# A change to a kernel

A Trainium2 kernel in raw Bass. Each change is traced through the code before it is run; then its result is given, and at the end why.

## The inputs

From the reference program:

~~~python
kernel_name = 'mk_adaln_ffn_d1_seqx_r4_7d5846'
~~~

The reference program's inputs, by name, type and shape:

~~~text
x: float32 [64, 64, 1024]
cond_128: float32 [64, 128]
L0_cond_W0: float32 [128, 128]
L0_cond_b0: float32 [128]
L0_cond_W1: float32 [128, 128]
L0_cond_b1: float32 [128]
L0_cond_W2: float32 [128, 8]
L0_cond_b2: float32 [8]
L0_cond_weight: float32 [8, 64, 64, 1]
L0_cond_bias_k: float32 [8, 64]
L0_ffn_weight: float32 [1024, 1024]
L0_ffn_bias: float32 [1024]
L0_ffn_lora_A: float32 [3, 16, 1024]
L0_ffn_lora_B: float32 [3, 1024, 16]
L0_ffn_lora_start_indices: int32 [4]
~~~

## The kernel

This version passes the check below. Parts that the changes do not touch are left out, as marked.

~~~python
from contextlib import ExitStack
import concourse.bass as bass
from concourse import mybir
BATCH = 64
CHAN = 64
HID = 1024
EMB = 128
NMIX = 8
NLORA = 3
RANK = 16
P = 128
SLOTS = P // CHAN
TILES = BATCH // SLOTS
PAIRS = TILES // 2
KC = HID // P
LR = NLORA * RANK
COLS = HID + LR
HK = KC // 2
HC = COLS // 2
PART = HC // 2
NPART = 2
XC = HK * P
A_AT = HC - LR
B11, B21, T2, T3, T1, B22, T4 = range(7)
NOPS = 7
OPS = ("P1", "P2", "P6", "P7", "P5", "P3", "P4")
LEFT = {"P1": "A11", "P2": "A12", "P6": "S2", "P7": "S3", "P5": "S1", "P3": "S4", "P4": "A22"}
RIGHT = {"P1": B11, "P2": B21, "P6": T2, "P7": T3, "P5": T1, "P3": B22, "P4": T4}
PLACE = {"A11": 0, "S1": 0, "A12": 1, "S4": 1, "S2": 2, "S3": 3, "A22": 4}
NPLACE = 5
PRODS = NPART * len(OPS)
SUMS = ("S1", "S3", "S2", "S4")
PLAIN_PAIRS = 2
FIRST_X = ((0, 0), (1, 0), (0, 1), (1, 1))
FIRST_PLACE = {(0, 0): 0, (0, 1): 1, (1, 1): 2, (1, 0): 3}
PLAIN = [[(i, j, n) for n in order for j in range(2) for i in range(2)] for order in ((0, 1), (1, 0))]
NPLAIN = len(PLAIN[0])
B_BLOCKS = [(0, 0), (1, 0), (0, 1), (1, 1)]
PIECE_KC = 2
PIECES = [(b, c) for b in B_BLOCKS for c in range(0, HK, PIECE_KC)]
QUADS = ("11", "21", "12", "22")
HALF = 512
NH = HID // HALF
HALVES = [slice(h * HALF, (h + 1) * HALF) for h in range(NH)]
WARM = (20, 5, 5, 15)
SR = SLOTS * RANK
GROUPS = 3
SLOT_ROWS = GROUPS * RANK
NCASE = NLORA + 1
MISC = GROUPS * SR
SUM_ROWS = GROUPS
BIAS = MISC + SLOTS * SUM_ROWS
UP_ROWS = BIAS + 2
TM_ROWS = BIAS - MISC
UP_DMAS = SLOTS * 2 + 1
UP_W = LR * HID // P
BIAS_W = HID // P
CASE_W = RANK * HID // P
CONST_PARTS = {"batch_of_row": TILES, "slots": GROUPS * SLOTS, "parity": SLOTS, "batches": BATCH, "low_rows": 1}
REP = P // NMIX
OSET = REP // SLOTS
OG = CHAN // OSET
COND_PARTS = {"cond": BATCH, "w0": P, "w1": P, "w2": NMIX, "b0": 1, "b1": 1}
WN = HID // P
WN_PLACES = 4
def adaln_ffn(nc, x, x_t, cond_pack, b2, mixw, bias_k, wa, up_b, b_rows, w_rows, a_rows, starts, consts, out):
# ... lines 67 to 69 left out
    ALU = mybir.AluOpType
    ACT = mybir.ActivationFunctionType
    AX_X = mybir.AxisListType.X
    up_dram = nc.dram_tensor("up_scratch", [NCASE, GROUPS, RANK * HID], F32, kind="Internal").ap()
    ws_dram = nc.dram_tensor("ws_scratch", [SUM_ROWS, NCASE, HID], F32, kind="Internal").ap()
    tm_dram = nc.dram_tensor("tm_scratch", [TM_ROWS, BATCH, CHAN], F32, kind="Internal").ap()
    mix_dram = nc.dram_tensor("mix_scratch", [TILES, P, CHAN], F32, kind="Internal").ap()
    bias_dram = nc.dram_tensor("bias_scratch", [2, HID], F32, kind="Internal").ap()
    ctx = ExitStack()
    with ctx:
        def sb(name, shape, dt=F32):
            return ctx.enter_context(nc.sbuf_tensor(name, shape, dt))
        def slab(name, size):
            sb(name, [P, size // 4])
            return nc.sbuf_base - size
        def at(name, shape, place, dt=F32):
            return nc.alloc_sbuf_tensor_at(name, shape, dt, offset=place)
        def ps(name, shape):
            return ctx.enter_context(nc.psum_tensor(name, shape, F32))
        def sem(name):
            return ctx.enter_context(nc.semaphore(name))
        wa_hi = sb("wa_hi", [P, NOPS, HK, HC], F32R)
        w_place = slab("w_slab", NOPS * HK * HC * 4)
        wa_lo = at("wa_lo", [P, NOPS, HK, HC], w_place, F32R)
        w_raw = at("w_raw", [P, NOPS, HK, HC], w_place)
        RAW = {(0, 0): T1, (1, 0): T4, (0, 1): T3, (1, 1): T2}
        HI = {(0, 0): B11, (1, 0): B21, (0, 1): T4, (1, 1): B22}
# ... lines 97 to 106 left out
        cond_part, pos = {}, 0
# ... lines 108 to 110 left out
        h1 = at("h1", [P, BATCH], u_place + 1344)
        h2 = at("h2", [P, BATCH], u_place + 1600)
# ... lines 113 to 116 left out
        bias_k_sb = at("bias_k_sb", [NMIX, CHAN], u_place + 3840)
        agg_b_hi = at("agg_b_hi", [BATCH, CHAN], u_place + 4096, F32R)
        agg_b_lo = at("agg_b_lo", [BATCH, CHAN], u_place + 4352)
# ... lines 120 to 148 left out
        b2_sb = sb("b2_sb", [BATCH, NMIX])
# ... lines 150 to 175 left out
        acc_a, acc_x = group_a[:, :, 0:PART], group_x[:, :, 0:PART]
        cond_ps = t_ps
# ... lines 178 to 186 left out
        w_in = [sem(f"w_in{n}") for n in range(len(PIECES))]
        wn_in = [sem(f"wn_in{n}") for n in range(WN_PLACES)]
        cond_in = sem("cond_in")
        b2_in = sem("b2_in")
        mixw_in = sem("mixw_in")
        bias_k_in = sem("bias_k_in")
# ... lines 193 to 213 left out
        h1_ready = sem("h1_ready")
        h2_summed = sem("h2_summed")
        h2_ready = sem("h2_ready")
        logits_summed = sem("logits_summed")
# ... lines 218 to 225 left out
        agg_b_summed = sem("agg_b_summed")
        agg_b_hi_ready = sem("agg_b_hi_ready")
        agg_b_lo_ready = sem("agg_b_lo_ready")
# ... lines 229 to 250 left out
        w_hi_ready = sem("w_hi_ready")
        w_lo_ready = sem("w_lo_ready")
# ... lines 253 to 282 left out
        LAST = PAIRS - 1
        def is_pair(q, n):
            return isinstance(q, int) and q == n
        def all_pairs(engine, body):
            body(PLAIN_PAIRS)
            with engine.Fori(PLAIN_PAIRS + 1, LAST) as q:
                body(q)
            body(LAST)
        def prod_by(q, name, part=NPART - 1):
            return q * PRODS + (OPS.index(name) * NPART + part + 1 - PLAIN_PAIRS * PRODS)
        def sum_by(q, name):
            return q * len(SUMS) + (SUMS.index(name) + 1 - PLAIN_PAIRS * len(SUMS))
        def split_by(q):
            return q - (PLAIN_PAIRS - 1)
        def plain_by(q, i, j, n):
            return q * NPLAIN + PLAIN[q].index((i, j, n)) + 1
        def tile_by(q, i):
            return q * 2 + (2 - i)
        def blk_by(q, i):
            return q * 2 + (i + 1)
        def half_by(q, i, h):
            return q * 4 + (2 * i + h + 1)
        quad_at = {"11": (0, 0), "12": (0, 1), "21": (1, 0), "22": (1, 1)}
        def quad(part, name):
            i, n = quad_at[name]
            return part[:, i, n * HC:(n + 1) * HC].rearrange("p (n c) -> p n c", n=NPART)
        def x_half(i, j):
            return raw[:, i, j * XC:(j + 1) * XC]
        def left_raw(name):
            return {"A11": x_half(0, 0), "A12": x_half(0, 1), "A22": x_half(1, 1), "S1": s1_raw[:],
                    "S3": x_half(1, 0), "S2": x_half(0, 0), "S4": x_half(0, 1)}[name]
        @block.sync
        def _(sp):
            def load_first(q, k):
                i, j = FIRST_X[k]
                sp.dma_start(x_half(i, j), x_t[q][:, i, j * XC:(j + 1) * XC]).then_inc(x_first_in[k], 16)
            def load_w(n):
                (j, half), c = PIECES[n]
                sp.dma_start(w_raw[:, RAW[j, half], c:c + PIECE_KC, :], wa[B_BLOCKS.index((j, half))][:, c:c + PIECE_KC, :]).then_inc(w_in[n], 16)
            def load_wn(n):
                place = n % WN_PLACES
                if n >= WN_PLACES:
                    sp.wait_ge(wn_summed, n - WN_PLACES + 1)
                if n == 0:
                    sp.dma_start(wn_sb[0:LR, 0, :], a_rows).then_inc(wn_in[0], 16)
                else:
                    sp.dma_start(wn_sb[:, place, :], w_rows[n - 1]).then_inc(wn_in[place], 16)
            def load_blk(j, i):
                for b in range(SLOTS):
                    own = slice(b * CHAN, (b + 1) * CHAN)
                    sp.dma_start(blk_f[own, i, own], mix_dram[j][own, :]).then_inc(blk_in[i], 16)
            def case_of(j, slot):
                return sp.value_load(case_i[0:1, bass.ds(j * SLOTS + slot, 1)], min_val=0, max_val=NCASE - 1)
            def fill_ranks(j, i, cases):
                for slot, case in enumerate(cases):
                    sp.dma_start(b_sel[slot * SLOT_ROWS:(slot + 1) * SLOT_ROWS, i, :].bitcast(F32),
                                 up_dram[bass.ds(case, 1), :, :].rearrange("c g (r o) -> (c g r) o", o=HID)).then_inc(up_in[i], 16)
                sp.dma_start(t_parts[MISC:BIAS, i, :].bitcast(F32),
                             tm_dram.rearrange("n b c -> n (b c)")[:, bass.ts(j, P)]).then_inc(up_in[i], 16)
            def fill_sums(i, cases):
                for slot, case in enumerate(cases):
                    lo = MISC + slot * SUM_ROWS
                    sp.dma_start(b_sel[lo:lo + SUM_ROWS, i, :].bitcast(F32),
                                 ws_dram[:, bass.ds(case, 1), :].rearrange("g c o -> (g c) o")).then_inc(up_in[i], 16)
            def load_x(j, i):
                sp.dma_start(xo[:, i, :], x[j]).then_inc(x_in[i], 16)
            def load_raw(q):
                sp.dma_start(x_half(0, 0), x_t[q][:, 0, 0:XC]).then_inc(raw_in, 16)
                sp.dma_start(raw[:, 1, :], x_t[q][:, 1, :]).then_inc(raw_in, 16)
            def load_raw12(q):
                sp.dma_start(x_half(0, 1), x_t[q][:, 0, XC:]).then_inc(raw12_in, 16)
            sp.dma_start(cond_all[:], cond_pack).then_inc(cond_in, 16)
            load_first(0, 0)
            load_w(0)
            load_w(1)
            load_first(0, 1)
            sp.dma_start(b2_sb[:], b2.to_broadcast([BATCH, NMIX])).then_inc(b2_in, 16)
            load_first(0, 2)
            load_first(0, 3)
            load_w(2)
            load_w(3)
            sp.dma_start(bias_k_sb[:], bias_k).then_inc(bias_k_in, 16)
            sp.dma_start(const_all[:], consts).then_inc(const_in, 16)
            sp.dma_start(starts_i[:], starts.to_broadcast([P, NLORA + 1])).then_inc(starts_in, 16)
            sp.dma_start(up_raw[:], up_b).then_inc(up_raw_in, 16)
            load_w(4)
            load_w(5)
            sp.wait_ge(mixw_cleared, 1)
            for b in range(SLOTS):
                sp.dma_start(mixw_sb[b * CHAN:(b + 1) * CHAN, :, b, :], mixw).then_inc(mixw_in, 16)
            load_w(6)
            load_w(7)
            load_wn(0)
            load_wn(1)
            for k in range(len(FIRST_X)):
                sp.wait_ge(x0_lo, k + 1)
                load_first(1, k)
            load_wn(2)
            sp.dma_start(b_cols[:], b_rows).then_inc(b_cols_in, 16)
            sp.wait_ge(up_hi_ready, 1)
            sp.wait_ge(up_lo_ready, 1)
# ... lines 384 to 388 left out
            for n, part in enumerate((up_hi, up_lo)):
                sp.dma_start(bias_dram[n, :].rearrange("(p f) -> p f", p=P), part[:, UP_W:].bitcast(F32)).then_inc(up_out, 16)
            load_wn(3)
            sp.wait_ge(ones_made, 1)
# ... lines 393 to 419 left out
            for g, part in enumerate((ws_hi, ws_hi, ws_lo)):
                sp.dma_start(ws_dram[g, :, :].rearrange("c (b o) -> (c b) o", o=P), part[:].bitcast(F32)).then_inc(ws_out, 16)
            for i in range(2):
                load_x(i, i)
# ... lines 424 to 426 left out
            def store(q, i):
                sp.wait_ge(half_added, half_by(q, i, 1))
                sp.dma_start(out[q * 2 + i], xo[:, i, :]).then_inc(stored[i], 16)
            def reload_blk(q):
                sp.wait_ge(t_mixed, q * 2)
                sp.wait_ge(blk_lo_ready, q * 2)
                for i in range(2):
                    load_blk(q * 2 + i, i)
            def refill(q, i):
                j = q * 2 + i
                cases = [case_of(j, slot) for slot in range(SLOTS)]
                sp.wait_ge(half_done, half_by(q - 1, i, 1))
                fill_ranks(j, i, cases)
                fill_sums(i, cases)
            def reload_x(q, i):
                sp.wait_ge(stored[i], q * 16)
                load_x(q * 2 + i, i)
            def first_tile(q):
                reload_blk(q)
                refill(q, 0)
                store(q - 1, 0)
                reload_x(q, 0)
            def second_tile(q):
                reload_x(q, 1)
                refill(q, 1)
            first_tile(1)
            def body(q):
                store(q - 2, 1)
                if not is_pair(q, LAST):
                    sp.wait_ge(xs_lo_ready["A22"], split_by(q))
                    load_raw(q + 1)
                second_tile(q - 1)
                if not is_pair(q, LAST):
                    sp.wait_ge(xs_lo_ready["S4"], split_by(q))
                    load_raw12(q + 1)
                first_tile(q)
# ... lines 463 to 473 left out
        def _(pool):
# ... lines 475 to 477 left out
            pool.affine_select(out=diag[:], in_=diag[:], compare_op=ALU.is_ge, fill=0.0, base=0,
                               pattern=[[-NMIX, REP]], channel_multiplier=1).then_inc(consts_begun, 1)
            pool.wait_ge(consts_begun, 2)
            pool.affine_select(out=diag[:], in_=diag[:], compare_op=ALU.is_ge, fill=0.0, base=NMIX - 1,
                               pattern=[[NMIX, REP]], channel_multiplier=-1).then_inc(diag_made, 1)
            pool.memset(ident[:], 0.0).then_inc(consts_begun, 1)
            pool.wait_ge(consts_begun, 3)
# ... lines 485 to 488 left out
        @block.scalar
        def _(act):
            def x_first_high(q, k):
                i, j = FIRST_X[k]
                act.wait_ge(x_first_in[k], (q + 1) * 16)
                if q > 0:
                    act.wait_ge(plain_done, max(plain_by(q - 1, i, j, n) for n in range(2)))
                act.activation(xs[:, FIRST_PLACE[i, j], 0, :], x_half(i, j), ACT.Copy).then_inc(x0_hi, 1)
            def w_high(n):
                b, c = PIECES[n]
                act.wait_ge(w_in[n], 16)
                act.activation(wa_hi[:, HI[b], c:c + PIECE_KC, :], w_raw[:, RAW[b], c:c + PIECE_KC, :], ACT.Copy).then_inc(w_hi_ready, 1)
            def t_op_high(k, made):
                act.wait_ge(w_sum_ready, made)
                act.activation(wa_hi[:, k, :, :], w_raw[:, k, :, :], ACT.Copy).then_inc(t_op_hi[k], 1)
            def left_high(q, name, free):
                if name in SUMS:
                    act.wait_ge(s_made, sum_by(q, name))
                elif name == "A12":
                    act.wait_ge(raw12_in, split_by(q) * 16)
                else:
                    act.wait_ge(raw_in, split_by(q) * 32)
                if free is not None:
                    act.wait_ge(prods, prod_by(*free))
                act.activation(xs[:, PLACE[name], 0, :], left_raw(name), ACT.Copy).then_inc(xs_hi_ready[name], 1)
            def left_high_first(name, i, j):
                act.wait_ge(plain_done, max(plain_by(PLAIN_PAIRS - 1, i, j, n) for n in range(2)))
                left_high(PLAIN_PAIRS, name, None)
            def z_high(name, source):
                act.activation(quad(z_hi, name), source, ACT.Copy).then_inc(z_hi_ready[name], 1)
            def copy_p1(q):
                act.wait_ge(prods, prod_by(q, "P1"))
                act.wait_ge(z_lo_ready["12"], q)
                act.wait_ge(p_ready[0], q)
                act.activation(u[:, 0, :, :], acc_a, ACT.Copy).then_inc(p1_copied, 1)
            def z11_high(q):
                act.wait_ge(c11_made, q)
                act.wait_ge(half_done, half_by(q - 1, 0, 1))
                z_high("11", u[:, 1, :, :])
            def z12_high(q):
                act.wait_ge(c12_made, q)
                act.wait_ge(half_done, half_by(q - 1, 0, 1))
                z_high("12", u[:, 0, :, :])
            def z22_high(q):
                act.wait_ge(c22_made, q)
                act.wait_ge(half_done, half_by(q - 1, 1, 1))
                z_high("22", c22_raw[:])
            def z21_high(q):
                act.wait_ge(c21_made, q * NPART)
                act.wait_ge(half_done, half_by(q - 1, 1, 1))
                z_high("21", u[:, 2, :, :])
            def blk_high(q, i):
                if not is_pair(q, 0):
                    act.wait_ge(half_done, half_by(q - 1, i, 1))
                act.wait_ge(blk_in[i], (q + 1) * 16 * SLOTS)
                act.activation(blk_hi[:, i, :], blk_f[:, i, :], ACT.Copy).then_inc(blk_hi_ready, 1)
            def t_high(q, i):
                act.wait_ge(t_mixed, tile_by(q, i))
                act.activation(t_parts[0:MISC, i, :], tile_ps[i][0:MISC, 0:P], ACT.Copy).then_inc(t_hi_ready, 1)
            def evict_mix(n):
                act.wait_ge(mix_summed, n + 1)
                lo = n * 2 * OSET
                act.activation(mix[:, :, lo:lo + 2 * OSET].rearrange("p t o -> p o t"),
                               mix_ps[n][:].rearrange("p (o t) -> p o t", t=TILES), ACT.Copy).then_inc(mix_ready, 1)
            def sum_wn(n):
                place = n % WN_PLACES
                act.wait_ge(wn_in[place], 16 * (n // WN_PLACES + 1))
                if n == 0:
                    act.activation(wn_sb[0:LR, 0, :], wn_sb[0:LR, 0, :], ACT.Copy, accum_out=a_sum[:, 0:1]).then_inc(wn_summed, 1)
                else:
                    act.activation(wn_sb[:, place, :], wn_sb[:, place, :], ACT.Copy, accum_out=ws_col[:, 0, n - 1:n]).then_inc(wn_summed, 1)
            def tm_rows():
                act.wait_ge(const_in, 16)
                act.wait_ge(agg_b_hi_ready, 1)
                act.wait_ge(agg_b_lo_ready, 1)
                for n in range(SLOTS):
                    own, pos = const["parity"][0:BATCH, n:n + 1], n * SUM_ROWS
                    act.activation(tm_sb[:, pos:pos + SUM_ROWS:2, :],
                                   agg_b_hi[:].bitcast(F32).unsqueeze(1).to_broadcast([BATCH, 2, CHAN]),
                                   ACT.Copy, scale=own).then_inc(tm_ready, 1)
                    act.activation(tm_sb[:, pos + 1, :], agg_b_lo[:], ACT.Copy, scale=own).then_inc(tm_ready, 1)
            def plain_high(name, group, done):
                act.wait_ge(plain_done, done)
                z_high(name, group)
            act.wait_ge(warm_ready, 1)
            act.activation(warm[:, 0:1], warm[:, 0:1], ACT.Gelu).then_inc(warmed, 1)
            act.wait_ge(h1_summed, 1)
            act.activation(h1[:], cond_ps[:, 0:BATCH], ACT.Gelu, bias=cond_part["b0"]).then_inc(h1_ready, 1)
            x_first_high(0, 0)
            act.wait_ge(h2_summed, 1)
            act.activation(h2[:], cond_ps[:, BATCH:2 * BATCH], ACT.Gelu, bias=cond_part["b1"]).then_inc(h2_ready, 1)
            w_high(0)
            w_high(1)
            x_first_high(0, 1)
            act.wait_ge(top_ready, 1)
            act.activation(expd[:], logits[:], ACT.Exp, bias=neg_top[:, 0:1],
                           accum_out=exp_sum[:, 0:1]).then_inc(exp_ready, 1)
            x_first_high(0, 2)
            x_first_high(0, 3)
            w_high(2)
            w_high(3)
            act.wait_ge(diag_ready, 1)
            act.activation(att_t[:], cond_ps[0:NMIX, 192:192 + BATCH], ACT.Copy).then_inc(att_t_ready, 1)
            act.wait_ge(up_raw_in, 16)
            act.activation(up_hi[:], up_raw[:], ACT.Copy).then_inc(up_hi_ready, 1)
            w_high(4)
            w_high(5)
            act.wait_ge(agg_b_summed, 1)
            act.activation(agg_b_hi[:], cond_ps[0:BATCH, 0:CHAN], ACT.Copy).then_inc(agg_b_hi_ready, 1)
            plain_high("11", acc_a, plain_by(0, 0, 1, 0))
            w_high(6)
            w_high(7)
            for n in range(3):
                evict_mix(n)
            plain_high("21", acc_x, plain_by(0, 1, 1, 0))
            evict_mix(3)
            for n in range(3):
                sum_wn(n)
            x_first_high(1, 0)
            t_op_high(T1, 1)
            sum_wn(3)
            plain_high("12", acc_a, plain_by(0, 0, 1, 1))
            x_first_high(1, 1)
            x_first_high(1, 2)
            sum_wn(4)
            plain_high("22", acc_x, plain_by(0, 1, 1, 1))
# ... lines 615 to 621 left out
            tm_rows()
            act.wait_ge(plain_done, plain_by(1, 1, 0, 1))
            t_op_high(T3, 2)
            sum_wn(5)
            t_op_high(T4, 4)
            act.wait_ge(tm_out, 16)
            act.wait_ge(plain_done, plain_by(1, 0, 1, 1))
            act.activation(u[:, 0, :, :], acc_a, ACT.Copy).then_inc(c12_made, 1)
            sum_wn(6)
            act.wait_ge(mix_out, 16)
            act.wait_ge(plain_done, plain_by(1, 1, 1, 1))
            act.activation(c22_raw[:], acc_x, ACT.Copy).then_inc(c22_made, 1)
            for n in range(7, WN + 1):
                sum_wn(n)
            left_high_first("A11", 0, 0)
            act.wait_ge(ws_turned, 1)
            act.activation(ws_hi[:], ws_ps, ACT.Copy).then_inc(ws_hi_ready, 1)
            left_high_first("S3", 1, 0)
            act.wait_ge(plain_done, plain_by(1, 0, 1, 0))
            act.activation(u[:, 1, :, :], acc_a, ACT.Copy).then_inc(c11_made, 1)
            left_high_first("A12", 0, 1)
            act.wait_ge(plain_done, plain_by(1, 1, 1, 0))
            for n in range(NPART):
                act.activation(u[:, 2, n, :], acc_x[:, n, :], ACT.Copy).then_inc(c21_made, 1)
            left_high_first("S2", 1, 1)
            z12_high(1)
# ... lines 648 to 685 left out
        def _(dve):
            dve.memset(idle[:], 0.0).then_inc(idle_ready, 1)
            dve.memset(warm[:], 0.0).then_inc(warm_ready, 1)
            def x_first_low(q, k):
                i, j = FIRST_X[k]
                place = FIRST_PLACE[i, j]
                dve.wait_ge(x0_hi, q * len(FIRST_X) + k + 1)
                dve.tensor_tensor(xs[:, place, 1, :], x_half(i, j), xs[:, place, 0, :].bitcast(F32), ALU.subtract).then_inc(x0_lo, 1)
            def w_low(n):
                b, c = PIECES[n]
                part, k = (wa_hi, T3) if b == (0, 1) else (wa_lo, HI[b])
                dve.wait_ge(w_hi_ready, n + 1)
                dve.tensor_tensor(part[:, k, c:c + PIECE_KC, :], w_raw[:, RAW[b], c:c + PIECE_KC, :],
                                  wa_hi[:, HI[b], c:c + PIECE_KC, :].bitcast(F32), ALU.subtract).then_inc(w_lo_ready, 1)
            def w_sum(dst, a, b, before):
                if before:
                    dve.wait_ge(w_sum_ready, before)
                dve.tensor_tensor(w_raw[:, dst, :, :], w_raw[:, a, :, :], w_raw[:, b, :, :], ALU.subtract).then_inc(w_sum_ready, 1)
            def t_op_low(k):
                dve.wait_ge(t_op_hi[k], 1)
                dve.tensor_tensor(wa_lo[:, k, :, :], w_raw[:, k, :, :], wa_hi[:, k, :, :].bitcast(F32), ALU.subtract).then_inc(t_op_lo[k], 1)
            def left_sum(q, name):
                if name == "S1":
# ... lines 709 to 712 left out
                elif name == "S3":
                    dve.wait_ge(s_made, sum_by(q, "S1"))
                    dve.tensor_tensor(x_half(1, 0), x_half(0, 0), x_half(1, 0), ALU.subtract).then_inc(s_made, 1)
                elif name == "S2":
                    dve.wait_ge(s_made, sum_by(q, "S3"))
                    dve.wait_ge(xs_lo_ready["A11"], split_by(q))
                    dve.tensor_tensor(x_half(0, 0), s1_raw[:], x_half(0, 0), ALU.subtract).then_inc(s_made, 1)
                else:
                    dve.wait_ge(s_made, sum_by(q, "S2"))
                    dve.wait_ge(xs_lo_ready["A12"], split_by(q))
                    dve.tensor_tensor(x_half(0, 1), x_half(0, 1), x_half(0, 0), ALU.subtract).then_inc(s_made, 1)
            def left_low(q, name):
                place = PLACE[name]
                dve.wait_ge(xs_hi_ready[name], split_by(q))
                dve.tensor_tensor(xs[:, place, 1, :], left_raw(name), xs[:, place, 0, :].bitcast(F32),
                                  ALU.subtract).then_inc(xs_lo_ready[name], 1)
            def make_c11(q):
                dve.wait_ge(prods, prod_by(q, "P2"))
                dve.wait_ge(p1_copied, split_by(q))
                dve.wait_ge(z_lo_ready["11"], q)
                dve.tensor_tensor(u[:, 1, :, :], acc_x, u[:, 0, :, :], ALU.add).then_inc(c11_made, 1)
            def make_u2(q):
                dve.wait_ge(prods, prod_by(q, "P6"))
                dve.wait_ge(c11_made, q)
                dve.tensor_tensor(u[:, 0, :, :], acc_a, u[:, 0, :, :], ALU.add).then_inc(u2_made, 1)
            def make_u3(q):
                dve.wait_ge(prods, prod_by(q, "P7"))
                dve.wait_ge(u2_made, split_by(q))
                dve.wait_ge(z_lo_ready["21"], q)
                dve.tensor_tensor(u[:, 2, :, :], acc_x, u[:, 0, :, :], ALU.add).then_inc(u3_made, 1)
            def make_u4(q):
                dve.wait_ge(prods, prod_by(q, "P5"))
                dve.wait_ge(u3_made, split_by(q))
                dve.tensor_tensor(u[:, 0, :, :], acc_a, u[:, 0, :, :], ALU.add).then_inc(u4_made, 1)
            def make_c22(q):
                dve.wait_ge(z_lo_ready["22"], q)
                dve.wait_ge(p_ready[1], q)
                dve.tensor_tensor(c22_raw[:], acc_a, u[:, 2, :, :], ALU.add).then_inc(c22_made, 1)
            def make_c12(q):
                dve.wait_ge(prods, prod_by(q, "P3"))
                dve.wait_ge(u4_made, split_by(q))
                dve.tensor_tensor(u[:, 0, :, :], acc_x, u[:, 0, :, :], ALU.add).then_inc(c12_made, 1)
            def make_c21(q, part):
                dve.wait_ge(prods, prod_by(q, "P4", part))
                dve.tensor_tensor(u[:, 2, part, :], acc_a[:, part, :], u[:, 2, part, :], ALU.add).then_inc(c21_made, 1)
            def z_low(q, name, source):
                dve.wait_ge(z_hi_ready[name], q + 1)
                dve.tensor_tensor(quad(z_lo, name), source, quad(z_hi, name).bitcast(F32), ALU.subtract).then_inc(z_lo_ready[name], 1)
            def p_chain(q, i, order, source):
                dve.tensor_tensor(p_own[:], source.rearrange("p (a r) -> p a r", a=NLORA),
                                  row_masks[:, q * 2 + i, :].unsqueeze(2).to_broadcast([P, NLORA, RANK]),
                                  ALU.mult).then_inc(p_owned, 1)
                dve.wait_ge(p_owned, q * 2 + (order + 1))
                dve.reduce_sum(p_sum[:], p_own[:].rearrange("p a r -> p r a"), AX_X).then_inc(p_summed, 1)
                dve.wait_ge(p_summed, q * 2 + (order + 1))
                dve.tensor_tensor(p_sel[:, i, :].rearrange("p (g r) -> p g r", r=RANK),
                                  p_sum[:].unsqueeze(1).to_broadcast([P, GROUPS * SLOTS, RANK]),
                                  const["slots"].unsqueeze(2).to_broadcast([P, GROUPS * SLOTS, RANK]),
                                  ALU.mult).then_inc(p_ready[i], 1)
            def blk_low(q, i):
                dve.wait_ge(blk_hi_ready, blk_by(q, i))
                dve.tensor_tensor(blk_lo[:, i, :], blk_f[:, i, :], blk_hi[:, i, :].bitcast(F32), ALU.subtract).then_inc(blk_lo_ready, 1)
            def t_low(q, i):
                dve.wait_ge(t_hi_ready, tile_by(q, i))
                ranks = t_parts[0:MISC, i, :]
                dve.scalar_tensor_tensor(out=ranks, in0=ranks.bitcast(F32), scalar=const["low_rows"][0:MISC, 0:1],
                                         in1=tile_ps[i][0:MISC, 0:P], op0=ALU.mult, op1=ALU.add).then_inc(t_lo_ready, 1)
            def add_x(q, i, h):
                dve.wait_ge(x_in[i], (q + 1) * 16)
                dve.wait_ge(half_done, half_by(q, i, h))
                dve.tensor_tensor(xo[:, i, HALVES[h]], out_ps[h][:], xo[:, i, HALVES[h]], ALU.add).then_inc(half_added, 1)
            def make_masks():
                dve.wait_ge(starts_in, 16)
                dve.wait_ge(const_in, 16)
                dve.tensor_copy(starts_f[:], starts_i[:]).then_inc(starts_ready, 1)
                dve.wait_ge(starts_ready, 1)
                batch = const["batch_of_row"]
                dve.tensor_scalar(under[:], batch, starts_f[:, 2:3], None, ALU.is_lt).then_inc(bounds_ready, 1)
                dve.tensor_scalar(over[:], batch, starts_f[:, 2:3], None, ALU.is_ge).then_inc(bounds_ready, 1)
                dve.wait_ge(bounds_ready, 2)
                for a, (start, side, bound) in enumerate(((1, ALU.is_ge, under), (3, ALU.is_lt, over), (3, ALU.is_ge, over))):
                    dve.scalar_tensor_tensor(out=row_masks[:, :, a], in0=batch, scalar=starts_f[:, start:start + 1],
                                             in1=bound[:], op0=side, op1=ALU.mult).then_inc(masks_ready, 1)
            def number_cases():
                batch = const["batches"]
                dve.tensor_scalar(case_f[:], batch, starts_f[:, 1:2], None, ALU.is_ge).then_inc(case_summed, 1)
                for n in range(2, NCASE):
                    dve.wait_ge(case_summed, n - 1)
                    dve.scalar_tensor_tensor(out=case_f[:], in0=batch, scalar=starts_f[:, n:n + 1], in1=case_f[:],
                                             op0=ALU.is_ge, op1=ALU.add).then_inc(case_summed, 1)
                dve.wait_ge(case_summed, NLORA)
                dve.tensor_copy(case_i[:], case_f[:]).then_inc(case_ready, 1)
            def sum_cases():
                dve.wait_ge(abc_summed, 1)
                dve.wait_ge(b_cols_in, 16)
                dve.tensor_tensor(b_cols[:], b_cols[:], abc_ps.unsqueeze(1).to_broadcast([P, WN, LR]), ALU.mult).then_inc(b_scaled, 1)
                dve.wait_ge(b_scaled, 1)
                dve.reduce_sum(b_red[:], b_cols[:].rearrange("p n (a r) -> p n a r", a=NLORA), AX_X).then_inc(b_red_ready, 1)
                dve.wait_ge(b_red_ready, 1)
                dve.wait_ge(wn_summed, WN + 1)
                dve.tensor_tensor(ws_col[:, 1:NCASE, :], b_red[:].rearrange("p n a -> p a n"),
                                  ws_col[:, 0:1, :].to_broadcast([P, NLORA, WN]), ALU.add).then_inc(ws_col_ready, 1)
            x_first_low(0, 0)
            w_low(0)
            w_low(1)
            x_first_low(0, 1)
            dve.wait_ge(logits_summed, 1)
            dve.wait_ge(b2_in, 16)
            dve.tensor_tensor(logits[:], cond_ps[0:BATCH, 128:128 + NMIX], b2_sb[:], ALU.add).then_inc(logits_ready, 1)
            dve.wait_ge(logits_ready, 1)
            dve.reduce_max(top[:], logits[:], AX_X).then_inc(soft, 1)
            dve.wait_ge(soft, 1)
            dve.tensor_scalar(neg_top[:], top[:], -1.0, None, ALU.mult).then_inc(top_ready, 1)
            x_first_low(0, 2)
            dve.wait_ge(exp_ready, 1)
            dve.reciprocal(exp_inv[:], exp_sum[:]).then_inc(soft, 1)
            dve.wait_ge(soft, 2)
            dve.tensor_scalar(att_rep[:], expd[:].unsqueeze(1).to_broadcast([BATCH, REP, NMIX]),
                              exp_inv[:, 0:1], None, ALU.mult).then_inc(att_ready, 1)
            x_first_low(0, 3)
            w_low(2)
            w_low(3)
            dve.wait_ge(att_t_summed, 1)
            dve.wait_ge(diag_made, 1)
            for b in range(SLOTS):
                rows, groups = slice(b * CHAN, (b + 1) * CHAN), slice(b * OSET, (b + 1) * OSET)
                own = cond_ps[rows, 192:192 + BATCH].rearrange("p (t b) -> p b t", b=SLOTS)[:, b, :]
                dve.tensor_tensor(att_diag[rows, :, :], own.unsqueeze(1).to_broadcast([CHAN, OSET, TILES]),
                                  diag[rows, groups].unsqueeze(2).to_broadcast([CHAN, OSET, TILES]),
                                  ALU.mult).then_inc(diag_ready, 1)
            dve.wait_ge(up_hi_ready, 1)
            dve.tensor_tensor(up_lo[:], up_raw[:], up_hi[:].bitcast(F32), ALU.subtract).then_inc(up_lo_ready, 1)
            make_masks()
            w_low(4)
            w_low(5)
            w_sum(T1, T3, T1, 0)
            dve.wait_ge(agg_b_hi_ready, 1)
            dve.tensor_tensor(agg_b_lo[:], cond_ps[0:BATCH, 0:CHAN], agg_b_hi[:].bitcast(F32),
                              ALU.subtract).then_inc(agg_b_lo_ready, 1)
            z_low(0, "11", acc_a)
            w_low(6)
            w_low(7)
            z_low(0, "21", acc_x)
            w_sum(T3, T2, T3, 1)
            w_sum(T2, T2, T1, 2)
            x_first_low(1, 0)
            w_sum(T4, T4, T2, 3)
            z_low(0, "12", acc_a)
            dve.wait_ge(masks_ready, NLORA)
            p_chain(0, 0, 0, group_a[:, 1, PART - LR:PART])
            x_first_low(1, 1)
            x_first_low(1, 2)
            z_low(0, "22", acc_x)
            p_chain(0, 1, 1, group_x[:, 1, PART - LR:PART])
# ... lines 867 to 875 left out
            dve.wait_ge(wn_summed, 1)
            dve.tensor_copy(a_rep[:], a_sum[:, 0:1].to_broadcast([LR, P])).then_inc(a_rep_ready, 1)
            t_op_low(T3)
            dve.wait_ge(up_lo_ready, 1)
# ... lines 880 to 885 left out
            dve.wait_ge(ws_hi_ready, 1)
            dve.tensor_tensor(ws_lo[:], ws_ps, ws_hi[:].bitcast(F32), ALU.subtract).then_inc(ws_lo_ready, 1)
            left_low(PLAIN_PAIRS, "S3")
            def p_12(q):
                dve.wait_ge(c12_made, q)
                p_chain(q, 0, 0 if is_pair(q, 1) else 1, u[:, 0, 1, PART - LR:PART])
            def p_22(q):
                dve.wait_ge(c22_made, q)
                p_chain(q, 1, 1 if is_pair(q, 1) else 0, c22_raw[:, 1, PART - LR:PART])
# ... lines 895 to 997 left out
        def _(pe):
            def keep_warm(n):
                for _ in range(n):
                    pe.matmul(spare_ps[:, 0:P], idle[:], idle[:], start=True, stop=True)
            pe.wait_ge(idle_ready, 1)
            keep_warm(WARM[0])
            pe.wait_ge(cond_in, 16)
            pe.matmul(cond_ps[:, 0:BATCH], cond_part["w0"], cond_part["cond"], start=True, stop=True).then_inc(h1_summed, 1)
            keep_warm(WARM[1])
            pe.wait_ge(h1_ready, 1)
            pe.matmul(cond_ps[:, BATCH:2 * BATCH], cond_part["w1"], h1[:], start=True, stop=True).then_inc(h2_summed, 1)
            keep_warm(WARM[2])
            pe.wait_ge(h2_ready, 1)
            pe.matmul(cond_ps[0:BATCH, 128:128 + NMIX], h2[:], cond_part["w2"], start=True, stop=True).then_inc(logits_summed, 1)
            keep_warm(WARM[3])
            def plain(q, n):
                i, j, half = PLAIN[q][n]
                group = (group_a, group_x)[i]
                place = FIRST_PLACE[i, j]
                pe.wait_ge(x0_lo, q * len(FIRST_X) + FIRST_X.index((i, j)) + 1)
                if q == 0 and n in (4, 5):
                    pe.wait_ge(z_lo_ready[("11", "21")[i]], 1)
                elif q == 1 and n in (0, 1):
                    pe.wait_ge(z_lo_ready[("12", "22")[i]], 1)
                    pe.wait_ge(p_ready[i], 1)
                elif q == 1 and n in (4, 5):
                    pe.wait_ge((c12_made, c22_made)[i], 1)
                block_of = (j, half)
                hi = wa_hi[:, HI[block_of], :, :]
                lo = wa_hi[:, T3, :, :] if block_of == (0, 1) else wa_lo[:, HI[block_of], :, :]
                for c in range(HK):
                    if q == 0 and i == 0 and c % PIECE_KC == 0:
                        pe.wait_ge(w_lo_ready, PIECES.index((block_of, c)) + 1)
                    own = slice(c * P, (c + 1) * P)
                    for part in range(NPART):
                        cols = slice(part * PART, (part + 1) * PART)
                        for k, (x_part, w_part) in enumerate(((0, hi), (0, lo), (1, hi))):
                            mm = pe.matmul(group[:, part, 0:PART], xs[:, place, x_part, own], w_part[:, c, cols],
                                           start=(j == 0 and c == 0 and k == 0), stop=(j == 1 and c == HK - 1 and k == 2))
                mm.then_inc(plain_done, 1)
            def product(q, name, part):
                group = group_x if name in ("P2", "P7", "P3") else group_a
                left, op = LEFT[name], RIGHT[name]
# ... lines 1041 to 1049 left out
                elif name == "P1":
                    pe.wait_ge(c21_made, q * NPART + (part + 1 - 2 * NPART))
                elif part == 0:
                    before = {"P2": (c12_made, q - 1), "P6": (p1_copied, split_by(q)), "P7": (c11_made, q),
# ... lines 1054 to 1062 left out
            def products(q, *names):
                for name in names:
                    for part in range(NPART):
                        product(q, name, part)
            def mix_p(q, i):
                pe.wait_ge(p_ready[i], q + 1)
                pe.wait_ge(blk_in[i], (q + 1) * 16 * SLOTS)
                if is_pair(q, 0):
                    pe.wait_ge(agg_b_lo_ready, 1)
                    pe.wait_ge(mix_ready, OG // 2)
                else:
                    pe.wait_ge(t_lo_ready, tile_by(q - 1, i))
                pe.matmul(tile_ps[i][0:MISC, 0:P], p_sel[:, i, :], blk_f[:, i, :], start=True, stop=True).then_inc(t_mixed, 1)
            def mix_z(q, i, h):
                if h == 0:
                    pe.wait_ge(blk_lo_ready, blk_by(q, i))
                    pe.wait_ge(z_lo_ready["11" if i == 0 else "21"], q + 1)
                else:
                    pe.wait_ge(z_lo_ready["12" if i == 0 else "22"], q + 1)
                if not (is_pair(q, 0) and i == 0):
                    pe.wait_ge(half_added, half_by(q, i, h) - 2)
# ... lines 1084 to 1091 left out
                pe.matmul(out_ps[h][:], t_parts[0:UP_ROWS, i, :], b_sel[0:UP_ROWS, i, HALVES[h]],
                          start=False, stop=True).then_inc(half_done, 1)
            def attention():
                pe.wait_ge(ident_made, 1)
                pe.wait_ge(att_ready, 1)
                pe.matmul(cond_ps[:, 192:192 + BATCH], att_rep[:].rearrange("b g k -> b (g k)"), ident[0:BATCH, 0:BATCH],
                          start=True, stop=True).then_inc(att_t_summed, 1)
            def mixing(n):
                if n == 0:
                    pe.wait_ge(mixw_in, 16 * SLOTS)
                    pe.wait_ge(diag_ready, SLOTS)
                if n == 3:
                    pe.wait_ge(mix_ready, 1)
                for k in range(2):
                    cols = slice(k * OSET * TILES, (k + 1) * OSET * TILES)
                    mm = pe.matmul(mix_ps[n][:, cols], mixw_sb[:, 2 * n + k, :, :].rearrange("p b i -> p (b i)"),
                                   att_diag[:].rearrange("p o t -> p (o t)"), start=True, stop=True)
                mm.then_inc(mix_summed, 1)
            def mix_bias():
                pe.wait_ge(bias_k_in, 16)
                pe.wait_ge(att_t_ready, 1)
                pe.matmul(cond_ps[0:BATCH, 0:CHAN], att_t[:], bias_k_sb[:], start=True, stop=True).then_inc(agg_b_summed, 1)
            plain(0, 0)
            attention()
            plain(0, 1)
            plain(0, 2)
            mix_bias()
            for n in range(3):
                mixing(n)
            plain(0, 3)
            mixing(3)
            for n in range(4, NPLAIN):
                plain(0, n)
            plain(1, 0)
            for i in (1, 0):
                mix_p(0, i)
            for n in range(1, 4):
                plain(1, n)
            pe.wait_ge(a_rep_ready, 1)
            pe.matmul(abc_ps, a_rep[:], ident[0:LR, 0:LR], start=True, stop=True).then_inc(abc_summed, 1)
            plain(1, 4)
            plain(1, 5)
            pe.wait_ge(ws_col_ready, 1)
            pe.matmul(ws_ps, ws_col[:].rearrange("p c n -> p (c n)"), ident[:], start=True, stop=True).then_inc(ws_turned, 1)
            plain(1, 6)
            plain(1, 7)
# ... lines 1138 to 1178 left out
def kernel(**inputs):
# ... lines 1180 to 1182 left out
    def layout(a, shape, axes):
        return np.ascontiguousarray(np.transpose(np.reshape(a, shape), axes))
    row = np.arange(P).reshape(P, 1)
    slot_of_row = row // CHAN
    shape_consts = {
# ... lines 1188 to 1190 left out
        "batches": np.tile(np.arange(BATCH), (P, 1)),
# ... lines 1192 to 1216 left out
    args = {name: nc.dram_tensor(f"in_{name}", a.shape, mybir.dt.from_np(a.dtype), kind="ExternalInput").ap()
            for name, a in arrays.items()}
    out = nc.dram_tensor("out", (TILES, P, HID), mybir.dt.float32, kind="ExternalOutput").ap()
# ... lines 1220 to 1223 left out
~~~

## The check

Each version is built for the chip and then run in the instruction-level simulator with its race detector on. The run must end, and the outputs must be finite and agree with the reference within bounds. A version can fail by a data race, a semaphore race, a deadlock, NaN or inf, wrong values, a read of memory that it has not written, or a refusal by the build. The simulator fills memory that was never written with NaN and refuses most reads of bytes that still belong to an earlier tile. The race detector takes semaphore waits and drains, with what follows from them, as order. Queue order serves between TensorE's matmuls and transposes, except in the row-tile case below; on another engine it does not order a compute instruction's write after an earlier compute instruction's read, whatever the distance. It also counts as data races, when nothing orders them, two engines on one PSUM bank and 32-partition quadrant, reads included; two matmuls from different row tiles of one tiling mode into one bank and quadrant; and two Pool instructions in which different Q7 cores both read or both write the same 16 partitions, the cores being counted from each operand's start partition. A wait on an engine's compute instruction covers its earlier compute instructions. Most reads of SBUF or PSUM bytes last written under another tensor's name are refused, padding included.

## Change 1, to the kernel above

~~~diff
--- before.py
+++ after.py
@@ -36,13 +36,12 @@
 PLAIN = [[(i, j, n) for n in order for j in range(2) for i in range(2)] for order in ((0, 1), (1, 0))]
 NPLAIN = len(PLAIN[0])
 B_BLOCKS = [(0, 0), (1, 0), (0, 1), (1, 1)]
-PIECE_KC = 2
-PIECES = [(b, c) for b in B_BLOCKS for c in range(0, HK, PIECE_KC)]
+PIECES = [(b, c, 1 if b == (0, 0) else 2) for b in B_BLOCKS for c in range(0, HK, 1 if b == (0, 0) else 2)]
 QUADS = ("11", "21", "12", "22")
 HALF = 512
 NH = HID // HALF
 HALVES = [slice(h * HALF, (h + 1) * HALF) for h in range(NH)]
-WARM = (20, 5, 5, 15)
+WARM = (28, 24)
 SR = SLOTS * RANK
 GROUPS = 3
 SLOT_ROWS = GROUPS * RANK
@@ -317,8 +316,8 @@
                 i, j = FIRST_X[k]
                 sp.dma_start(x_half(i, j), x_t[q][:, i, j * XC:(j + 1) * XC]).then_inc(x_first_in[k], 16)
             def load_w(n):
-                (j, half), c = PIECES[n]
-                sp.dma_start(w_raw[:, RAW[j, half], c:c + PIECE_KC, :], wa[B_BLOCKS.index((j, half))][:, c:c + PIECE_KC, :]).then_inc(w_in[n], 16)
+                b, c, size = PIECES[n]
+                sp.dma_start(w_raw[:, RAW[b], c:c + size, :], wa[B_BLOCKS.index(b)][:, c:c + size, :]).then_inc(w_in[n], 16)
             def load_wn(n):
                 place = n % WN_PLACES
                 if n >= WN_PLACES:
@@ -351,27 +350,27 @@
                 sp.dma_start(raw[:, 1, :], x_t[q][:, 1, :]).then_inc(raw_in, 16)
             def load_raw12(q):
                 sp.dma_start(x_half(0, 1), x_t[q][:, 0, XC:]).then_inc(raw12_in, 16)
+            load_first(0, 0)
             sp.dma_start(cond_all[:], cond_pack).then_inc(cond_in, 16)
-            load_first(0, 0)
-            load_w(0)
-            load_w(1)
-            load_first(0, 1)
-            sp.dma_start(b2_sb[:], b2.to_broadcast([BATCH, NMIX])).then_inc(b2_in, 16)
-            load_first(0, 2)
-            load_first(0, 3)
             load_w(2)
             load_w(3)
-            sp.dma_start(bias_k_sb[:], bias_k).then_inc(bias_k_in, 16)
+            load_first(0, 1)
+            load_first(0, 2)
+            sp.dma_start(b2_sb[:], b2.to_broadcast([BATCH, NMIX])).then_inc(b2_in, 16)
+            load_w(4)
+            load_w(5)
+            load_first(0, 3)
             sp.dma_start(const_all[:], consts).then_inc(const_in, 16)
             sp.dma_start(starts_i[:], starts.to_broadcast([P, NLORA + 1])).then_inc(starts_in, 16)
+            sp.dma_start(bias_k_sb[:], bias_k).then_inc(bias_k_in, 16)
             sp.dma_start(up_raw[:], up_b).then_inc(up_raw_in, 16)
-            load_w(4)
-            load_w(5)
+            load_w(6)
+            load_w(7)
             sp.wait_ge(mixw_cleared, 1)
             for b in range(SLOTS):
                 sp.dma_start(mixw_sb[b * CHAN:(b + 1) * CHAN, :, b, :], mixw).then_inc(mixw_in, 16)
-            load_w(6)
-            load_w(7)
+            load_w(8)
+            load_w(9)
             load_wn(0)
             load_wn(1)
             for k in range(len(FIRST_X)):
@@ -495,9 +494,9 @@
                     act.wait_ge(plain_done, max(plain_by(q - 1, i, j, n) for n in range(2)))
                 act.activation(xs[:, FIRST_PLACE[i, j], 0, :], x_half(i, j), ACT.Copy).then_inc(x0_hi, 1)
             def w_high(n):
-                b, c = PIECES[n]
+                b, c, size = PIECES[n]
                 act.wait_ge(w_in[n], 16)
-                act.activation(wa_hi[:, HI[b], c:c + PIECE_KC, :], w_raw[:, RAW[b], c:c + PIECE_KC, :], ACT.Copy).then_inc(w_hi_ready, 1)
+                act.activation(wa_hi[:, HI[b], c:c + size, :], w_raw[:, RAW[b], c:c + size, :], ACT.Copy).then_inc(w_hi_ready, 1)
             def t_op_high(k, made):
                 act.wait_ge(w_sum_ready, made)
                 act.activation(wa_hi[:, k, :, :], w_raw[:, k, :, :], ACT.Copy).then_inc(t_op_hi[k], 1)
@@ -570,34 +569,38 @@
             def plain_high(name, group, done):
                 act.wait_ge(plain_done, done)
                 z_high(name, group)
+            for n in range(2):
+                b, c, size = PIECES[n]
+                act.dma_start(w_raw[:, RAW[b], c:c + size, :], wa[B_BLOCKS.index(b)][:, c:c + size, :]).then_inc(w_in[n], 16)
             act.wait_ge(warm_ready, 1)
             act.activation(warm[:, 0:1], warm[:, 0:1], ACT.Gelu).then_inc(warmed, 1)
+            x_first_high(0, 0)
+            w_high(0)
             act.wait_ge(h1_summed, 1)
             act.activation(h1[:], cond_ps[:, 0:BATCH], ACT.Gelu, bias=cond_part["b0"]).then_inc(h1_ready, 1)
-            x_first_high(0, 0)
+            for n in range(1, 4):
+                w_high(n)
+            x_first_high(0, 1)
             act.wait_ge(h2_summed, 1)
             act.activation(h2[:], cond_ps[:, BATCH:2 * BATCH], ACT.Gelu, bias=cond_part["b1"]).then_inc(h2_ready, 1)
-            w_high(0)
-            w_high(1)
-            x_first_high(0, 1)
+            x_first_high(0, 2)
+            w_high(4)
+            w_high(5)
             act.wait_ge(top_ready, 1)
             act.activation(expd[:], logits[:], ACT.Exp, bias=neg_top[:, 0:1],
                            accum_out=exp_sum[:, 0:1]).then_inc(exp_ready, 1)
-            x_first_high(0, 2)
             x_first_high(0, 3)
-            w_high(2)
-            w_high(3)
             act.wait_ge(diag_ready, 1)
             act.activation(att_t[:], cond_ps[0:NMIX, 192:192 + BATCH], ACT.Copy).then_inc(att_t_ready, 1)
             act.wait_ge(up_raw_in, 16)
             act.activation(up_hi[:], up_raw[:], ACT.Copy).then_inc(up_hi_ready, 1)
-            w_high(4)
-            w_high(5)
+            w_high(6)
+            w_high(7)
             act.wait_ge(agg_b_summed, 1)
             act.activation(agg_b_hi[:], cond_ps[0:BATCH, 0:CHAN], ACT.Copy).then_inc(agg_b_hi_ready, 1)
             plain_high("11", acc_a, plain_by(0, 0, 1, 0))
-            w_high(6)
-            w_high(7)
+            w_high(8)
+            w_high(9)
             for n in range(3):
                 evict_mix(n)
             plain_high("21", acc_x, plain_by(0, 1, 1, 0))
@@ -692,11 +695,11 @@
                 dve.wait_ge(x0_hi, q * len(FIRST_X) + k + 1)
                 dve.tensor_tensor(xs[:, place, 1, :], x_half(i, j), xs[:, place, 0, :].bitcast(F32), ALU.subtract).then_inc(x0_lo, 1)
             def w_low(n):
-                b, c = PIECES[n]
+                b, c, size = PIECES[n]
                 part, k = (wa_hi, T3) if b == (0, 1) else (wa_lo, HI[b])
                 dve.wait_ge(w_hi_ready, n + 1)
-                dve.tensor_tensor(part[:, k, c:c + PIECE_KC, :], w_raw[:, RAW[b], c:c + PIECE_KC, :],
-                                  wa_hi[:, HI[b], c:c + PIECE_KC, :].bitcast(F32), ALU.subtract).then_inc(w_lo_ready, 1)
+                dve.tensor_tensor(part[:, k, c:c + size, :], w_raw[:, RAW[b], c:c + size, :],
+                                  wa_hi[:, HI[b], c:c + size, :].bitcast(F32), ALU.subtract).then_inc(w_lo_ready, 1)
             def w_sum(dst, a, b, before):
                 if before:
                     dve.wait_ge(w_sum_ready, before)
@@ -813,9 +816,11 @@
                 dve.tensor_tensor(ws_col[:, 1:NCASE, :], b_red[:].rearrange("p n a -> p a n"),
                                   ws_col[:, 0:1, :].to_broadcast([P, NLORA, WN]), ALU.add).then_inc(ws_col_ready, 1)
             x_first_low(0, 0)
-            w_low(0)
-            w_low(1)
+            for n in range(4):
+                w_low(n)
             x_first_low(0, 1)
+            x_first_low(0, 2)
+            w_low(4)
             dve.wait_ge(logits_summed, 1)
             dve.wait_ge(b2_in, 16)
             dve.tensor_tensor(logits[:], cond_ps[0:BATCH, 128:128 + NMIX], b2_sb[:], ALU.add).then_inc(logits_ready, 1)
@@ -823,15 +828,13 @@
             dve.reduce_max(top[:], logits[:], AX_X).then_inc(soft, 1)
             dve.wait_ge(soft, 1)
             dve.tensor_scalar(neg_top[:], top[:], -1.0, None, ALU.mult).then_inc(top_ready, 1)
-            x_first_low(0, 2)
+            w_low(5)
             dve.wait_ge(exp_ready, 1)
             dve.reciprocal(exp_inv[:], exp_sum[:]).then_inc(soft, 1)
             dve.wait_ge(soft, 2)
             dve.tensor_scalar(att_rep[:], expd[:].unsqueeze(1).to_broadcast([BATCH, REP, NMIX]),
                               exp_inv[:, 0:1], None, ALU.mult).then_inc(att_ready, 1)
             x_first_low(0, 3)
-            w_low(2)
-            w_low(3)
             dve.wait_ge(att_t_summed, 1)
             dve.wait_ge(diag_made, 1)
             for b in range(SLOTS):
@@ -843,15 +846,15 @@
             dve.wait_ge(up_hi_ready, 1)
             dve.tensor_tensor(up_lo[:], up_raw[:], up_hi[:].bitcast(F32), ALU.subtract).then_inc(up_lo_ready, 1)
             make_masks()
-            w_low(4)
-            w_low(5)
+            w_low(6)
+            w_low(7)
             w_sum(T1, T3, T1, 0)
             dve.wait_ge(agg_b_hi_ready, 1)
             dve.tensor_tensor(agg_b_lo[:], cond_ps[0:BATCH, 0:CHAN], agg_b_hi[:].bitcast(F32),
                               ALU.subtract).then_inc(agg_b_lo_ready, 1)
             z_low(0, "11", acc_a)
-            w_low(6)
-            w_low(7)
+            w_low(8)
+            w_low(9)
             z_low(0, "21", acc_x)
             w_sum(T3, T2, T3, 1)
             w_sum(T2, T2, T1, 2)
@@ -1004,12 +1007,6 @@
             pe.wait_ge(cond_in, 16)
             pe.matmul(cond_ps[:, 0:BATCH], cond_part["w0"], cond_part["cond"], start=True, stop=True).then_inc(h1_summed, 1)
             keep_warm(WARM[1])
-            pe.wait_ge(h1_ready, 1)
-            pe.matmul(cond_ps[:, BATCH:2 * BATCH], cond_part["w1"], h1[:], start=True, stop=True).then_inc(h2_summed, 1)
-            keep_warm(WARM[2])
-            pe.wait_ge(h2_ready, 1)
-            pe.matmul(cond_ps[0:BATCH, 128:128 + NMIX], h2[:], cond_part["w2"], start=True, stop=True).then_inc(logits_summed, 1)
-            keep_warm(WARM[3])
             def plain(q, n):
                 i, j, half = PLAIN[q][n]
                 group = (group_a, group_x)[i]
@@ -1026,8 +1023,9 @@
                 hi = wa_hi[:, HI[block_of], :, :]
                 lo = wa_hi[:, T3, :, :] if block_of == (0, 1) else wa_lo[:, HI[block_of], :, :]
                 for c in range(HK):
-                    if q == 0 and i == 0 and c % PIECE_KC == 0:
-                        pe.wait_ge(w_lo_ready, PIECES.index((block_of, c)) + 1)
+                    for m, (b, first, _) in enumerate(PIECES):
+                        if q == 0 and i == 0 and (b, first) == (block_of, c):
+                            pe.wait_ge(w_lo_ready, m + 1)
                     own = slice(c * P, (c + 1) * P)
                     for part in range(NPART):
                         cols = slice(part * PART, (part + 1) * PART)
@@ -1112,15 +1110,21 @@
                 pe.wait_ge(att_t_ready, 1)
                 pe.matmul(cond_ps[0:BATCH, 0:CHAN], att_t[:], bias_k_sb[:], start=True, stop=True).then_inc(agg_b_summed, 1)
             plain(0, 0)
+            pe.wait_ge(h1_ready, 1)
+            pe.matmul(cond_ps[:, BATCH:2 * BATCH], cond_part["w1"], h1[:], start=True, stop=True).then_inc(h2_summed, 1)
+            plain(0, 1)
+            pe.wait_ge(h2_ready, 1)
+            pe.matmul(cond_ps[0:BATCH, 128:128 + NMIX], h2[:], cond_part["w2"], start=True, stop=True).then_inc(logits_summed, 1)
+            plain(0, 2)
+            plain(0, 3)
             attention()
-            plain(0, 1)
-            plain(0, 2)
+            plain(0, 4)
             mix_bias()
             for n in range(3):
                 mixing(n)
-            plain(0, 3)
+            plain(0, 5)
             mixing(3)
-            for n in range(4, NPLAIN):
+            for n in range(6, NPLAIN):
                 plain(0, n)
             plain(1, 0)
             for i in (1, 0):
~~~

### Trace

1. Hunks in order.
 - `PIECES` becomes triples. Block (0,0) is split into four size-1 pieces (0 to 3) and each other block into two size-2 pieces, giving 4,5 = (1,0), 6,7 = (0,1), 8,9 = (1,1). `WARM` has two entries.
 - `load_w` uses the size. `w_in` has 10 semaphores.
 - The SP order changes: x half 0 comes before `cond_all`, `load_w` runs 2 to 9, and `bias_k_sb` moves later.
 - `w_high` uses the size.
 - The ACT queue issues the DMAs of pieces 0 and 1. The order of `x_first_high`, `w_high`, h1, h2, exp changes.
 - `w_low` uses the size, and the DVE order changes.
 - PE: the h2 and logits matmuls leave the warm-up. `plain` looks up piece waits by a loop.
 - PE: `attention()` moves after `plain(0, 3)`, and `mix_bias()` and mixing 0 to 2 move after `plain(0, 4)`. `mixing(3)` moves after `plain(0, 5)`.

2. Piece coverage. `range(0, HK, 1)` with HK = 4 gives c = 0,1,2,3, and the others give c = 0,2. ACT loads 0 and 1, SP loads 2 to 9, so each `w_in[n]` gets exactly one 16. `w_high` runs 0, then 1..3, 4, 5, 6, 7, 8, 9, and `w_low` runs in the same order, so `w_hi_ready >= n + 1` and `w_lo_ready >= m + 1` still name piece n and m. The counts agree.

3. Legality of the new DMA issue. `act.dma_start` moves F32 from DRAM to F32 `w_raw` with no cast. The Trainium skill's DMA page allows plain copies on the ACT queue. Destination `w_raw[:, T1, 0:1]` and `[:, T1, 1:2]` is read only by `w_high`/`w_low` and later by `w_sum(T1, ...)`, each after `w_in[n]` or what follows from it. SP's pieces 2 and 3 write other columns. No clash is visible here.

4. Can the `wa_lo` and `w_raw` overlay be hit by the new order? The raw places are T1=4, T4=6, T3=3, T2=2. The low parts go to `wa_lo` places 0, 1 and 5, and for block (0,1) to `wa_hi[T3]`. The places are disjoint before any `w_sum`, whatever the piece size.

5. Can the conditioning chain stall? PE emits `h1_summed` in the warm-up, after `cond_in`. ACT has passed `x_first_high(0, 0)` and `w_high(0)`, which need only DMAs, so h1 follows. ACT then does `w_high(1..3)` and `x_first_high(0, 1)`. DVE does `x_first_low(0, 0)` and `w_low(0..3)`, giving `x0_lo` = 1 and `w_lo_ready` = 4. `plain(0, 0)` needs 1 and 1,2,3,4, so it runs. PE then waits for `h1_ready`, already given, and gives `h2_summed`, and ACT makes h2. `plain(0, 1)` is (i,j,half) = (1,0,0), needs `x0_lo >= 2`, and is met by `x_first_low(0, 1)`.

6. Next, the logits. PE waits for `h2_ready` and writes `cond_ps[0:BATCH, 128:136]`. DVE has passed `x_first_low(0, 2)` and `w_low(4)`. ACT supplies these with `x_first_high(0, 2)` and `w_high(4)`, before its wait on `top_ready`. DVE makes `top_ready`, then `w_low(5)`. `plain(0, 2)` is (0,1,0): `x0_lo >= 3`, and pieces 4 and 5 need `w_lo_ready` 5 and 6. Met. ACT gives `exp_ready` and `x_first_high(0, 3)`, and DVE gives `att_ready` and `x0_lo` = 4. `plain(0, 3)` is (1,1,0) and needs 4. It runs.

7. `cond_ps` hazards. h2 writes the bank after `h1_ready`, so after ACT's read. Logits write after `h2_ready`. `attention()` waits for `att_ready`, which lies after DVE's read of the logits. No two engines use the bank unordered here, so the moved matmuls are covered by those waits.

8. `attention()` gives `att_t_summed`. DVE writes `att_diag` twice, giving `diag_ready` 1 and 2. ACT copies `att_t`, then `up_hi`, then does `w_high(6)` and `w_high(7)`. DVE does `up_lo`, `make_masks()`, `w_low(6)`, `w_low(7)` and `w_sum(T1, T3, T1, 0)`. `w_lo_ready` reaches 8.

9. `plain(0, 4)`: `PLAIN[0]` has order n, j, i, so index 4 is (0, 0, 1): i=0, j=0, half=1. It meets `if q == 0 and n in (4, 5): pe.wait_ge(z_lo_ready[("11", "21")[i]], 1)`, that is `z_lo_ready["11"] >= 1`. Who supplies it at this point? Only `z_low(0, "11", acc_a)` on DVE. In DVE's program it stands behind `dve.wait_ge(agg_b_hi_ready, 1)`, and it also needs `z_hi_ready["11"] >= 1`.

10. Supplier of `agg_b_hi_ready`: ACT, after `act.wait_ge(agg_b_summed, 1)`. `plain_high("11", acc_a, plain_by(0, 0, 1, 0))`, the supplier of `z_hi_ready["11"]`, follows in the same ACT stream, so it is behind that wait too.

11. Supplier of `agg_b_summed`: only the matmul in `mix_bias()`. In the new PE order the stream is `plain(0, 3)`, `attention()`, `plain(0, 4)`, `mix_bias()`. The old order had `mix_bias()` before `plain(0, 3)`, hence before `plain(0, 4)`. Now PE stands in `plain(0, 4)` at `z_lo_ready["11"] >= 1` with value 0. ACT stands at `agg_b_summed >= 1` with value 0. DVE stands at `agg_b_hi_ready >= 1` with value 0. The cycle is closed.

12. Could PE run past the wait to the `mix_bias()` matmul? The Trainium skill's TensorE page says only LDWEIGHTS is pulled ahead, while MATMULs stay in program order. An explicit wait in the PE stream holds everything behind it. `z_lo_ready["11"]` has no earlier increment: every other printed use of z_low is later in DVE's stream, and the omitted DVE parts lie later too. No DMA timing changes this.

13. Remaining places, briefly. `plain(0, 5)` is i=1 on block (0,1), without its own piece waits, and would lean on `plain(0, 4)`. `const_all` and `bias_k_sb` only change in SP order. SP's early stream waits only for `mixw_cleared`, whose producer is in omitted lines. `body`, `kernel`, `left_sum`, `mix_z` and `product` are partly left out and come after this point or do not touch the cycle.

14. Weighing. No printed access before the stall is unordered, and the piece bookkeeping holds. The moved `mix_bias()` makes a three-engine circular wait certain on every schedule, so the forecast is that the run never ends: PE at the `z_lo_ready["11"]` wait of `plain(0, 4)`, ACT at `agg_b_summed`, DVE at `agg_b_hi_ready`.

Verdict before the run: it deadlocks (chance of passing: 2 in 100).

### Result

The version deadlocked.

~~~text
DeadlockException: Deadlock detected!
simulate(): machine quiescent with 29 timeline(s) still parked — deadlock:
  core 0 I-1185: parked on SemWait { wait: SyncWait { sync_type: semaphore, id: 163, ant_name: Some("agg_b_hi_ready"), wait_mode: sem_ge_imm, wait_value: Some(1), wait_reg: None }, receive_overhead_ns: 7 }
  core 0 I-127: parked on SemWait { wait: SyncWait { sync_type: semaphore, id: 172, ant_name: Some("mix_ready"), wait_mode: sem_ge_imm, wait_value: Some(4), wait_reg: None }, receive_overhead_ns: 0 }
  core 0 I-1823: parked on SemWait { wait: SyncWait { sync_type: semaphore, id: 233, ant_name: Some("z_lo_11"), wait_mode: sem_ge_imm, wait_value: Some(1), wait_reg: None }, receive_overhead_ns: 12 }
[cut]
~~~

## Trying a fix

Steps 9 to 11 found this cycle: the cut message's `agg_b_hi_ready` and `z_lo_11` waits for 1 are its DVE and PE waits, and `mix_ready` for 4 is downstream. `mix_bias()` must precede `plain(0, 4)`; placing it after `attention()` keeps the other moves.

~~~diff
--- before.py
+++ after.py
@@ -1119,6 +1119,6 @@
             plain(0, 3)
             attention()
+            mix_bias()
             plain(0, 4)
-            mix_bias()
             for n in range(3):
                 mixing(n)
~~~

`mix_bias()` needs only `bias_k_in` and `att_t_ready`, both reachable after `attention()`, so `agg_b_summed` releases ACT, then DVE, then `plain(0, 4)`. Mixing 0 to 2 still precedes `plain(0, 5)`, as the evictions before `plain_high("21")` require. The PSUM write touches quadrants 0 and 1, whose readers are covered. The remaining risk is an overlay in left-out lines that relied on the old order of mixing or conditioning; it seems modest. Chance of passing: 85 in 100.

The patched version passed the check.

The run confirms that the circular wait is gone and that no second fault shows in the simulator; the patched version was not run on a chip. The patch cures the fault and gives up only running `plain(0, 4)` ahead of `mix_bias()`. "`mix_bias()` must precede `plain(0, 4)`" holds only with ACT and DVE as ordered: moving their "11" split before their agg_b waits is another place. Calling `mix_ready` downstream rests on left-out lines.

## Why change 1 failed

The rule comes from the code: a ring of waits in which each wait's only supplier stands behind another wait of the ring never opens, on any schedule. The kernel before the change has the same order of the agg_b and "11" steps on ACT and on DVE. It was protected by issuing `mix_bias()` before `plain(0, 3)`, hence before `plain(0, 4)`. The TensorE page of the Trainium skill keeps MATMULs in program order, so a chip would hang too (not run).

The trace in hindsight. The forecast was right, and by the real cause. Steps 9 to 11 decided it. Recounting gives index 4 = (0, 0, 1), pieces 6 and 7 for block (0,1), and `plain_by(0, 0, 1, 0)` = 3, already reached. Step 3 is too narrow in saying that the destination in `w_raw[:, T1]` is read only by `w_high`/`w_low` and `w_sum(T1, ...)`: `t_op_high(T1, 1)` and `w_sum(T2, T2, T1, 2)` read that place too, after `w_sum(T1, ...)` has overwritten it. Step 13's statement that the partly left-out functions "come after this point or do not touch the cycle" leaned on unseen lines. The result confirms the PE and DVE waits by name. ACT's wait follows from the code, as its entry is not shown. The passing run settles, for the simulator, the ACT issue of pieces 0 and 1, the new piece split and the later `attention()`, which the patched version keeps.

To carry over. When an instruction that raises a semaphore is moved later, past another block on the same engine, list the waits inside that block and trace each supplier through the other engines' program order, to see whether it stands behind a wait for the moved instruction's own increment.
